# A change to a kernel

A Trainium2 kernel in raw Bass. Each change is traced through the code before it is run; then its result is given, and at the end why.

## The inputs

From the reference program:

~~~python
kernel_name = 'mk_decoder_preln_d2_seqx_r4_165c09'
~~~

The reference program's inputs, by name, type and shape:

~~~text
x: float32 [16, 128, 256]
ctx_1024: float32 [16, 128, 256]
itok_Bx1xSx1_0_63: int32 [16, 1, 128, 1]
mask_BxSxS2_bf0: bool [16, 128, 128]
L0_attn_qk: float32 [256, 256]
L0_attn_ov: float32 [256, 256]
L0_xattn_Wq: float32 [256, 256]
L0_xattn_bq: float32 [256]
L0_xattn_Wk: float32 [256, 256]
L0_xattn_bk: float32 [256]
L0_xattn_Wv: float32 [256, 256]
L0_xattn_bv: float32 [256]
L0_ffn_w_router: float32 [256, 16]
L0_ffn_b_router: float32 [16]
L0_ffn_w1: float32 [1024, 256]
L0_ffn_b1: float32 [1024]
L0_ffn_w2: float32 [256, 1024]
L0_ffn_b2: float32 [256]
L1_attn_w_qkv: float32 [768, 256]
L1_attn_b_qkv: float32 [768]
L1_attn_w_o: float32 [256, 256]
L1_attn_b_o: float32 [256]
L1_xattn_ln_q_w: float32 [256]
L1_xattn_ln_q_b: float32 [256]
L1_xattn_w_q: float32 [256, 256]
L1_xattn_b_q: float32 [256]
L1_xattn_ln_k_w: float32 [256]
L1_xattn_ln_k_b: float32 [256]
L1_xattn_w_k: float32 [256, 256]
L1_xattn_b_k: float32 [256]
L1_xattn_ln_v_w: float32 [256]
L1_xattn_ln_v_b: float32 [256]
L1_xattn_w_v: float32 [256, 256]
L1_xattn_b_v: float32 [256]
L1_xattn_ln_o_w: float32 [256]
L1_xattn_ln_o_b: float32 [256]
L1_xattn_w_o: float32 [256, 256]
L1_xattn_b_o: float32 [256]
L1_ffn_gate_weight: float32 [8, 256]
L1_ffn_w_gate: float32 [8, 128, 256]
L1_ffn_w_up: float32 [8, 128, 256]
L1_ffn_w_down: float32 [8, 256, 128]
L1_ffn_ws_gate: float32 [256, 256]
L1_ffn_ws_up: float32 [256, 256]
L1_ffn_ws_down: float32 [256, 256]
~~~

## The kernel

This version passes the check below. Parts that the changes do not touch are left out, as marked.

~~~python
from contextlib import ExitStack
import numpy as np
import concourse.bass as bass
from concourse import mybir
P = 128
F32 = mybir.dt.float32
BF16 = mybir.dt.bfloat16
F16 = mybir.dt.float16
U8 = mybir.dt.uint8
I32 = mybir.dt.int32
ALU = mybir.AluOpType
ACT = mybir.ActivationFunctionType
AX = mybir.AxisListType
B, S, D = 16, 128, 256
C = D // P
H, DH = 16, 16
PAIRS = B // 2
T = 2 * S
NB, BLOCK, TOPB = 16, 64, 4
FF = NB * BLOCK // P
E, EI, SHI = 8, 128, 256
SH = SHI // P
TOPE = 2
ROUTE_SCALE = 2.5
EPS = 1e-5
NEG = -1.0e30
VEC = {}
# ... lines 28 to 30 left out
NVEC = sum(n for _, n in VEC.values())
ROWS = {}
# ... lines 33 to 35 left out
NROW = sum(n for _, n in ROWS.values())
def program(nc, x, ctxT, ctx, tokq, tokk, mask, ident, causal, expand, vec, rows, lnb,
# ... lines 38 to 40 left out
    with stack:
        def sb(name, shape, dt=F32):
            return stack.enter_context(nc.sbuf_tensor(name, shape, dt))
        def sem(name):
            return stack.enter_context(nc.semaphore(name))
        X = sb("X", [P, B, D])
        idn = sb("idn", [P, P])
        idnb = sb("idnb", [P, P], BF16)
        caus = sb("caus", [P, P])
        expb = sb("expb", [P, FF * P], BF16)
# ... lines 51 to 56 left out
        tq = sb("tq", [P, B], I32)
        mb0 = sb("mb0", [P, B, S], BF16)
        mb1 = sb("mb1", [P, B, S], BF16)
        bq = [sb(f"bq{i}", [P, C]) for i in range(2)]
# ... lines 61 to 71 left out
        def V(name, c=0):
            o = VEC[name][0] + c
            return vecs[:, o:o + 1]
        def R(name):
            o, n = ROWS[name]
            return rws[:, o:o + n]
# ... lines 78 to 85 left out
        bank = {n: stack.enter_context(nc.psum_tensor(n, [P, 512], F32)) for n in names}
# ... lines 87 to 147 left out
        def sems(names):
            return [sem(n) for n in names.split()]
# ... lines 150 to 156 left out
            "st_done mv_done ve_done rstd_done xn_done")
        x_ready = [sem(f"x_ready{f}") for f in range(5)]
        xadd = sem("xadd")
        s_out = sem("s_out")
        mx0_done, nmx0_done, sm0_done, ri0_done = sems(
            "mx0_done nmx0_done sm0_done ri0_done")
        mx_done, pH_done, pv_done, hb_done, va_done, vrest_done, vb_done, vc_done = sems(
            "mx_done pH_done pv_done hb_done va_done vrest_done vb_done vc_done")
        xmid = sem("xmid")
        cst_done, cmv_done, cve_done, crs_done, cn_done = sems(
            "cst_done cmv_done cve_done crs_done cn_done")
        v2_done, rq_done = sems("v2_done rq_done")
        rc_done, rs_done, ro_done, rcq_done, roq_done = sems(
            "rc_done rs_done ro_done rcq_done roq_done")
        hst_done, hmv_done, hve_done, hrs_done, hn_done = sems("hst_done hmv_done hve_done hrs_done hn_done")
        lmx_done, lsh_done, le_done, top_done, tops_done, kept_done, nm_done = sems(
            "lmx_done lsh_done le_done top_done tops_done kept_done nm_done")
        sig_done, top5_done, tops5_done, den_done, kept5_done, sel_done, rden_done, comb_done = sems(
            "sig_done top5_done tops5_done den_done kept5_done sel_done rden_done comb_done")
        sg_done, hm_done = sems("sg_done hm_done")
        def least(n):
            return max(n, 0) if isinstance(n, int) else n
        def past(n):
            return n + 1
        count_reg = {}
        def apart(eng, n):
            if isinstance(n, int):
                return max(n, 0)
            if eng not in count_reg:
                count_reg[eng] = stack.enter_context(eng.register("count"))
            eng.reg_mov(count_reg[eng], n)
            eng.wait_ge(s_const, 48)
            return count_reg[eng]
        def steps(eng, body):
            body(0, 0)
            with eng.Fori(1, PAIRS - 2, 2) as t:
                body(t, 1)
                body(t + 1, 0)
            body(PAIRS - 1, 1)
        def on(t, lo, hi):
            return not isinstance(t, int) or lo <= t <= hi
        PJ_BEFORE = [(1, 1), (2, 2), (2, 1), (2, 2), (3, 4), (1, 1)]
        PJ_AFTER = [(0, 0), (0, 0), (0, 0), (1, 1), (1, 1), (0, 0)]
        PJ_AFTER_D = [(0, 0), (0, 0), (0, 0), (1, 0), (1, 0), (0, 0)]
        PJ_FOLD = 2
        def pj_base(f, b, after=PJ_AFTER):
            n = sum(PAIRS * (PJ_BEFORE[g][b] + after[g][b]) for g in range(f))
            return n + PJ_FOLD * (f >= 3)
        def pj_before(f, b, p, i, after=PJ_AFTER):
            n = pj_base(f, b, after) + PJ_BEFORE[f][b] * p + i
            if isinstance(p, int) and p == 0 and f > 0:
                n -= after[f - 1][b]
            if (f, b, i) == (4, 0, 2):
                return n + after[f][b] * (max(p - 1, 0) if isinstance(p, int) else p - 1)
            return n + after[f][b] * (max(p - 2, 0) if isinstance(p, int) else p - 2)
        def pj_after(f, b, p, i, after=PJ_AFTER):
            n = pj_base(f, b, after) + after[f][b] * p + i
            if isinstance(p, int) and p == PAIRS - 1:
                n += PJ_BEFORE[f + 1][b] if after is PJ_AFTER or (f, b) != (4, 1) else 0
            if (f, b) == (4, 0) and (not isinstance(p, int) or p + 3 <= PAIRS):
                n -= 1
            return n + PJ_BEFORE[f][b] * (min(p + 3, PAIRS) if isinstance(p, int) else p + 3)
        def dr_before(f, b, p, i):
            return pj_before(f, b, p, i, PJ_AFTER_D)
        def dr_step(f, b, p):
            done = p - 1 if not isinstance(p, int) else max(p - 1, 0)
            return pj_base(f, b, PJ_AFTER_D) + PJ_BEFORE[f][b] * (p + 1) + PJ_AFTER_D[f][b] * done
        def dr_after(f, b, p, i):
            return pj_after(f, b, p, i, PJ_AFTER_D)
        PER_PAIR = {"sc0": [1, 4, 2, 4, 4, 5], "sc1": [0, 4, 2, 4, 4, 5],
                    "tp0": [1, 4, 2, 4, 4, 5], "tp1": [1, 4, 2, 4, 4, 5],
                    "ov0": [0, 1, 0, 1, 1, 0], "ov1": [0, 1, 0, 1, 1, 0]}
        def use(f, name, p, i=0):
            return PAIRS * sum(PER_PAIR[name][:f]) + PER_PAIR[name][f] * p + i
        ATT = {1: 0, 3: 1, 4: 2}
        def group(f, p, n):
            return PAIRS * 8 * ATT[f] + 8 * p + n
        def head(g, i):
            return 8 * (i // 2) + 2 * g + i % 2
        def pair(f, p):
            return PAIRS * f + p
        def att(f, p):
            return PAIRS * ATT[f] + p
        def landed(p, r):
            return 8 * p + 16 - 8 * r
        def xadds(f, n):
            return PAIRS * (f - 2) + n
        block = stack.enter_context(nc.Block())
        def xp(p):
            return X[:, bass.ds(2 * p, 2), :]
        def xs(p, j):
            return X[:, bass.ds(2 * p + j, 1), :].rearrange("p o d -> p (o d)")
        def heads(ap):
            return ap.rearrange("p (h d) -> p h d", h=H)
        def over(ap, n):
            return ap.unsqueeze(1).to_broadcast([P, n, ap.shape[1]])
        def along(ap, n):
            return ap.unsqueeze(2).to_broadcast([P, ap.shape[1], n])
        def four(name):
            return bank[name][:, :].rearrange("p (a s) -> p a s", a=4)
        @block.sync
        def _(sp):
            sp.dma_start(X[:, 0:2, :], x[:, 0:2, :]).then_inc(s_x0, 16)
            for dst, src in ((idn, ident), (caus, causal), (vecs, vec)):
                sp.dma_start(dst[:], src).then_inc(s_const, 16)
            for dst, src in ((Wqk, w_qk), (Wov, w_ov)):
                sp.dma_start(dst[:], src).then_inc(s_w[0], 16)
            sp.dma_start(X[:, 2:B, :], x[:, 2:B, :]).then_inc(s_x1, 16)
            for dst, src in ((mask4[:], mask), (tq[:], tokq), (tk, tokk)):
                sp.dma_start(dst, src).then_inc(s_mask, 16)
            for r in two:
                sp.dma_start(cT[r][:], ctxT[:, :, r * T:(r + 1) * T]).then_inc(s_ct[r], 16)
            for dst, src in ((rws, rows), (Wq0, w_q0), (Wk0, w_k0), (Wv0, w_v0)):
                sp.dma_start(dst[:], src).then_inc(s_w[1], 16)
            for dst, src in ((Wr0[:], w_r0), (W1[:], w_1), (W2[:], w_2), (expd, expand)):
                sp.dma_start(dst, src).then_inc(s_w[2], 16)
            for dst, src in ((Wqkv, w_qkv), (Wo1, w_o1)):
                sp.dma_start(dst[:], src).then_inc(s_w[3], 16)
            for dst, src in ((Wx, w_x), (lnbs, lnb)):
                sp.dma_start(dst[:], src).then_inc(s_w[4], 16)
            for dst, src in ((Wg, w_g), (Wgate, w_gate), (Wup, w_up), (Wdown, w_down),
                             (Wsg, ws_gate), (Wsu, ws_up), (Wsd, ws_down)):
                sp.dma_start(dst[:], src).then_inc(s_w[5], 16)
            with sp.Fori(2, PAIRS - 1, 2) as p:
                for r in two:
                    sp.wait_ge(filled["pj1"], pj_before(1, 1, p + r - 2, 0) + 1)
                    sp.dma_start(cT[r][:], ctxT[:, :, bass.ds((p + r) * T, T)]).then_inc(s_ct[r], 16)
            for r in two:
                sp.wait_ge(filled["pj1"], pj_before(1, 1, PAIRS - 2 + r, 0) + 1)
                sp.dma_start(cx[r][:], ctx[:, 2 * r:2 * r + 2, :]).then_inc(s_cx[r], 16)
            with sp.Fori(2, PAIRS - 1, 2) as p:
                for r in two:
                    sp.wait_ge(cn_done, least(p + r - 1))
                    sp.dma_start(cx[r][:], ctx[:, bass.ds(2 * (p + r), 2), :]).then_inc(s_cx[r], 16)
            for p in range(PAIRS):
                sp.wait_ge(drained["tp1"], use(5, "tp1", p, 4) + 1)
                sp.dma_start(out[:, 2 * p:2 * p + 2, :], X[:, 2 * p:2 * p + 2, :]).then_inc(s_out, 16)
            sp.wait_ge(s_out, 16 * PAIRS)
        @block.tensor
        def _(pe):
            mm = nc.tensor.matmul
            def turn(f, p, r):
                pe.wait_ge(xn_done, pair(f, p) + 1)
                pe.wait_ge(drained["pj0"], least(dr_before(f, 0, p, 0)))
                turn_pair("pj0", xn[r])
            def turn_pair(name, src):
                for c in range(C):
                    for j in two:
                        o = c * T + j * S
                        last = nc.tensor.transpose(bank[name][:, o:o + S], src[:, j, c * P:(c + 1) * P], idn[:])
                last.then_inc(filled[name], 1)
            def across(name, w, act, col=0):
                for o in range(C):
                    for c in range(C):
                        last = mm(bank[name][:, o * T:(o + 1) * T], w[:, c, col + o * P:col + (o + 1) * P],
                                  act[:, c, :], start=c == 0, stop=c == C - 1)
                last.then_inc(filled[name], 1)
            def along_tokens(name, act, w, n=D, col=0):
                for j in two:
                    for c in range(C):
                        last = mm(bank[name][:, j * n:(j + 1) * n], act[:, c, j * S:(j + 1) * S],
                                  w[:, c, col:col + n], start=c == 0, stop=c == C - 1)
                last.then_inc(filled[name], 1)
            def body0(t, r):
                q = 1 - r
                if on(t, 1, PAIRS):
                    p = t - 1
                    pe.wait_ge(sm0_done, p + 1)
                    for j in two:
                        last = nc.tensor.transpose(bank["tp0"][:, j * S:(j + 1) * S], pr[q][:, j, :], idn[:])
                    last.then_inc(filled["tp0"], 1)
                if on(t, 0, PAIRS - 1):
                    pe.wait_ge(drained["pj1"], dr_before(0, 1, t, 0) + 1)
                    pe.wait_ge(drained["sc0"], least(use(0, "sc0", t)))
                    for j in two:
                        s = slice(j * S, (j + 1) * S)
                        for c in range(C):
                            last = mm(bank["sc0"][:, s], qT[r][:, c, s], xnT[r][:, c, s],
                                      start=c == 0, stop=c == C - 1)
                    last.then_inc(filled["sc0"], 1)
                if on(t, 1, PAIRS):
                    p = t - 1
                    pe.wait_ge(drained["tp0"], use(0, "tp0", p) + 1)
                    for c in range(C):
                        for j in two:
                            o = c * T + j * S
                            last = mm(bank["tp1"][:, o:o + S], xn[q][:, j, c * P:(c + 1) * P], pT[q][:, j, :],
                                      start=True, stop=True)
                    last.then_inc(filled["tp1"], 1)
                if on(t, -1, PAIRS - 2):
                    turn(0, t + 1, q)
                if on(t, 1, PAIRS):
                    pe.wait_ge(drained["tp1"], use(0, "tp1", p) + 1)
                    pe.wait_ge(x_ready[0], past(p))
                    along_tokens("ov0", cnT[q], Wov)
                if on(t, -1, PAIRS - 2):
                    p = t + 1
                    pe.wait_ge(drained["pj0"], dr_before(0, 0, p, 0) + 1)
                    pe.wait_ge(drained["pj1"], least(dr_before(0, 1, p, 0)))
                    across("pj1", Wqk, xnT[q])
            WARM = {1: 1, 3: 2, 4: 2}
            def scores(f, p, r, n, masks):
                name, j, g = f"sc{n % 2}", n // 4, n % 4
                pe.wait_ge(drained[name], least(use(f, name, p, n // 2)))
                if masks is not None:
                    mm(bank[name][:, :], idnb[:],
                       masks[:, bass.ds(2 * p + j, 1), :].to_broadcast([P, 4, S]), start=True, stop=False,
                       skip_group_check=True)
                rows32 = slice(32 * g, 32 * g + 32)
                for c in range(C):
                    last = mm(bank[name][:, c * T:(c + 1) * T], qT[r][rows32, c, j * S:(j + 1) * S],
                              kM[r][rows32, c, j, :, :], start=masks is None, stop=True,
                              skip_group_check=True)
                last.then_inc(filled[name], 1)
            def turn_probs(f, p, n):
                name = f"tp{n % 2}"
                pe.wait_ge(drained[name], use(f, name, p, n // 2))
                for i in range(WARM[f]):
                    mm(bank[name][:, :], idnb[:], mb0[:, 0:4, :], start=True, stop=True)
                pe.wait_ge(drained[f"sc{n % 2}"], use(f, f"sc{n % 2}", p, n // 2) + 1)
                for i in range(4):
                    last = nc.tensor.transpose(bank[name][:, i * S:(i + 1) * S], pr[n % 2][:, i, :], idn[:])
                last.then_inc(filled[name], 1)
            def probs_times_values(f, p, r, n):
                j, g = n // 4, n % 4
                pe.wait_ge(drained[f"tp{n % 2}"], use(f, f"tp{n % 2}", p, n // 2) + 1)
                if g == 0 and isinstance(p, int) and p == 0 and j == 0 and f != 4:
                    pe.wait_ge(x_ready[f - 1], past(PAIRS))
                if n == 0:
                    pe.wait_ge(vc_done, att(f, p) + 1)
                for i in range(4):
                    h = head(g, i)
                    o = bank[f"ov{j}"][:, h * 2 * DH:(h + 1) * 2 * DH]
                    mm(o, pH[n % 2][:, i, :], v16[r][:, j, h, 0:2, :], start=True, stop=False,
                       skip_group_check=True)
                    mm(o[:, DH:2 * DH], pH[n % 2][:, i, :], v16[r][:, j, h, 2, :], start=False, stop=False,
                       skip_group_check=True)
                    last = mm(o, pL[n % 2][:, i, :], v16[r][:, j, h, 0:2, :], start=False, stop=True,
                              skip_group_check=True)
                last.then_inc(pv_done, 1)
            def attention(f, masks, before, after, qkv, first={}, first_after={}):
                def body(t, r):
                    q = 1 - r
                    for n in range(8):
                        if n in first and on(t, -1, PAIRS - 2):
                            first[n](t + 1, q)
                        if n in first_after and on(t, 1, PAIRS):
                            first_after[n](t - 1, q)
                        if on(t, 0, PAIRS - 1):
                            if n == 0:
                                qkv(t)
                            scores(f, t, r, n, masks)
                        if n >= 2 and on(t, 0, PAIRS - 1):
                            turn_probs(f, t, n - 2)
                        if n < 2 and on(t, 1, PAIRS):
                            turn_probs(f, t - 1, n + 6)
                        if n >= 4 and on(t, 0, PAIRS - 1):
                            probs_times_values(f, t, r, n - 4)
                        if n < 4 and on(t, 1, PAIRS):
                            probs_times_values(f, t - 1, q, n + 4)
                        if n in before and on(t, -1, PAIRS - 2):
                            before[n](t + 1, q)
                        if n in after and on(t, 1, PAIRS):
                            after[n](t - 1, q)
                return body
            def project_q1(p, r):
                pe.wait_ge(drained["pj1"], least(dr_before(1, 1, p, 1)))
                across("pj1", Wq0, xnT[r])
            def project_k1(p, r):
                pe.wait_ge(s_ct[r], landed(p, r))
                pe.wait_ge(drained["pj0"], dr_before(1, 0, p, 0) + 1)
                across("pj0", Wk0, cT[r])
            def project_v1(p, r):
                pe.wait_ge(drained["pj1"], least(dr_before(1, 1, p, 0)))
                along_tokens("pj1", cT[r], Wv0)
            def ready1(p):
                for b in two:
                    pe.wait_ge(drained[f"pj{b}"], least(dr_step(1, b, p)))
            body1 = attention(1, mb0, {2: lambda p, r: turn(1, p, r), 3: project_k1, 4: project_v1, 6: project_q1},
                      {}, ready1)
            def second(p, r, j):
                if j == 0:
                    pe.wait_ge(drained["tp1"], use(2, "tp1", p, 1) + 1)
                    pe.wait_ge(x_ready[2], past(p))
                for d in range(FF):
                    last = mm(bank["ov0"][:, j * D:(j + 1) * D], hT[r][:, d, j * S:(j + 1) * S],
                              W2[:, d, :], start=d == 0, stop=d == FF - 1)
                if j == 1:
                    last.then_inc(filled["ov0"], 1)
            def body2(t, r):
                q = 1 - r
                if on(t, 1, PAIRS):
                    second(t - 1, q, 0)
                if on(t, 0, PAIRS - 1):
                    pe.wait_ge(nm_done, t + 1)
                    pe.wait_ge(drained["pj0"], dr_before(2, 0, t, 1))
                    for j in two:
                        last = nc.tensor.transpose(bank["pj0"][:, j * S:(j + 1) * S], nm[:, j, :], idn[:])
                    last.then_inc(filled["pj0"], 1)
                if on(t, 1, PAIRS):
                    second(t - 1, q, 1)
                if on(t, 0, PAIRS - 1):
                    pe.wait_ge(drained["pj0"], dr_before(2, 0, t, 1) + 1)
                for c in range(FF):
                    if c == 1 and on(t, -1, PAIRS - 2):
                        turn(2, t + 1, q)
                    if c == 3 and on(t, -1, PAIRS - 2):
                        p = t + 1
                        pe.wait_ge(drained["pj0"], dr_before(2, 0, p, 0) + 1)
                        pe.wait_ge(drained["pj1"], dr_before(2, 1, p, 0))
                        along_tokens("pj1", xnT[q], Wr0, NB)
                    if on(t, 0, PAIRS - 1):
                        name = ("sc0", "sc1", "tp0", "tp1")[c % 4]
                        pe.wait_ge(drained[name], use(2, name, t, c // 4))
                        mm(bank[name][:, 0:T], expb[:, c * P:(c + 1) * P], nmT[r][:, :], start=True, stop=False)
                        for d in range(C):
                            last = mm(bank[name][:, 0:T], W1[:, d, c * P:(c + 1) * P], xnT[r][:, d, :],
                                      start=False, stop=d == C - 1)
                        last.then_inc(filled[name], 1)
            def project_q3(p, r):
                pe.wait_ge(drained["pj1"], least(dr_before(3, 1, p, 1)))
                across("pj1", Wqkv, xnT[r], 0)
            def project_k3(p, r):
                pe.wait_ge(drained["pj0"], least(dr_before(3, 0, p, 1)))
                across("pj0", Wqkv, xnT[r], D)
            def project_v3(p, r):
                pe.wait_ge(drained["pj0"], dr_before(3, 0, p, 0) + 1)
                pe.wait_ge(drained["pj1"], least(dr_before(3, 1, p, 0)))
                pe.wait_ge(x_ready[3], least(past(p - 2)))
                along_tokens("pj1", xnT[r], Wqkv, D, 2 * D)
            def turn_heads3(p, r):
                for j in two:
                    pe.wait_ge(drained[f"ov{j}"], use(3, f"ov{j}", p) + 1)
                pe.wait_ge(drained["pj0"], least(dr_after(3, 0, p, 0)))
                turn_pair("pj0", hd[r])
            def project_out3(p, r):
                pe.wait_ge(drained["pj0"], dr_after(3, 0, p, 0) + 1)
                pe.wait_ge(drained["pj1"], least(dr_after(3, 1, p, 0)))
                pe.wait_ge(x_ready[3], past(p))
                along_tokens("pj1", hdT, Wo1)
            def ready3(p):
                for b in two:
                    pe.wait_ge(drained[f"pj{b}"], least(dr_step(3, b, p)))
            body3 = attention(3, None, {2: lambda p, r: turn(3, p, r), 3: project_k3, 4: project_v3, 6: project_q3},
                      {7: project_out3}, ready3, {}, {7: turn_heads3})
            def turn_context(p, r):
                pe.wait_ge(cn_done, p + 1)
                pe.wait_ge(drained["pj1"], least(dr_before(4, 1, p, 0)))
                pe.wait_ge(x_ready[4], least(past(p - 2)))
                turn_pair("pj1", cn[r])
            def project_k4(p, r):
                pe.wait_ge(drained["pj1"], dr_before(4, 1, p, 0) + 1)
                along_tokens("pj1", cnT[r], Wx[:, 1])
                turn(4, p, r)
            def project_q4(p, r):
                pe.wait_ge(drained["pj0"], dr_before(4, 0, p, 0) + 1)
                along_tokens("pj0", xnT[r], Wx[:, 0])
            def project_v4(p, r):
                pe.wait_ge(drained["pj1"], least(dr_before(4, 1, p, 2)))
                along_tokens("pj1", cnT[r], Wx[:, 2])
            def turn_k(p, r):
                pe.wait_ge(ro_done, p + 1)
                pe.wait_ge(drained["pj1"], least(dr_before(4, 1, p, 3)))
                turn_pair("pj1", ro[:, 1])
            def turn_q(p, r):
                pe.wait_ge(roq_done, p + 1)
                pe.wait_ge(drained["pj0"], least(dr_before(4, 0, p, 2)))
                turn_pair("pj0", ro[:, 0])
            def turn_heads4(p, r):
                pe.wait_ge(hn_done, p + 1)
                pe.wait_ge(drained["pj0"], least(dr_after(4, 0, p, 0)))
                turn_pair("pj0", hn)
            def project_out4(p, r):
                pe.wait_ge(drained["pj0"], dr_after(4, 0, p, 0) + 1)
                pe.wait_ge(drained["pj1"], least(dr_after(4, 1, p, 0)))
                pe.wait_ge(x_ready[4], past(p))
                along_tokens("pj1", hdT, Wx[:, 3])
            def ready4(p):
                for b in two:
                    pe.wait_ge(drained[f"pj{b}"], least(dr_step(4, b, p)))
            body4 = attention(4, mb1, {2: turn_context, 3: project_k4, 4: project_q4, 5: project_v4, 6: turn_k},
                      {6: turn_heads4, 7: project_out4}, ready4, {7: turn_q})
            def up(t, r, e):
                name = f"sc{e % 2}"
                if isinstance(t, int) and t == 0 and e < 2:
                    pe.wait_ge(drained[name], least(use(5, name, 0)))
                else:
                    pe.wait_ge(hm_done, least(10 * t + e - 1))
                for i, w in enumerate((Wgate, Wup) if e < E else (Wsg, Wsu)):
                    o = e * P if e < E else (e - E) * P
                    for c in range(C):
                        last = mm(bank[name][:, i * T:(i + 1) * T], w[:, c, o:o + P], xnT[r][:, c, :],
                                  start=c == 0, stop=c == C - 1)
                last.then_inc(filled[name], 1)
            def down(t, e):
                name = f"tp{e % 2}"
                pe.wait_ge(hm_done, 10 * t + e + 1)
                pe.wait_ge(drained[name], least(use(5, name, t, e // 2)))
                w = Wdown[:, e, :] if e < E else Wsd[:, e - E, :]
                for j in two:
                    last = mm(bank[name][:, j * D:(j + 1) * D], hm[e % 2][:, j * S:(j + 1) * S], w,
                              start=True, stop=True)
                last.then_inc(filled[name], 1)
            def body5(t, r):
                q = 1 - r
                if on(t, 0, PAIRS - 1):
                    pe.wait_ge(drained["pj0"], dr_before(5, 0, t, 0) + 1)
                for e in range(E + SH):
                    if on(t, 0, PAIRS - 1):
                        up(t, r, e)
                        if e >= 2:
                            down(t, e - 2)
                    if on(t, 1, PAIRS) and e < 2:
                        down(t - 1, E + SH - 2 + e)
                    if e == 4 and on(t, -1, PAIRS - 2):
                        turn(5, t + 1, q)
                    if e == 6 and on(t, -1, PAIRS - 2):
                        pe.wait_ge(drained["pj0"], dr_before(5, 0, t + 1, 0) + 1)
                        if isinstance(t, int) and t == -1:
                            pe.wait_ge(drained["pj1"], least(dr_before(5, 1, 0, 0)))
                            pe.wait_ge(x_ready[4], past(PAIRS - 1))
                        else:
                            pe.wait_ge(sig_done, t + 1)
                        along_tokens("pj1", xnT[q], Wg, E)
            pe.wait_ge(s_const, 48)
            pe.wait_ge(s_w[0], 32)
            body0(-1, 1)
            steps(pe, body0)
            pe.wait_ge(s_w[1], 64)
            body1(-1, 1)
            body0(PAIRS, 0)
            pe.wait_ge(s_mb, 1)
            pe.wait_ge(s_bf, 1)
            steps(pe, body1)
            pe.wait_ge(s_w[2], 64)
            body2(-1, 1)
            body1(PAIRS, 0)
            pe.wait_ge(s_bf, 2)
            steps(pe, body2)
            pe.wait_ge(s_w[4], 32)
            for i in range(4):
                name = f"pj{i % 2}"
                pe.wait_ge(drained[name], least(pj_base(3, i % 2, PJ_AFTER_D) - PJ_FOLD + i // 2))
                for c in range(C):
                    last = mm(bank[name][:, 0:D], lnbs[:, i, c, :], Wx[:, i, c, :], start=c == 0, stop=c == C - 1)
                last.then_inc(filled[name], 1)
            pe.wait_ge(s_w[3], 32)
            body3(-1, 1)
            body2(PAIRS, 0)
            steps(pe, body3)
            pe.wait_ge(s_folded, 4)
            body4(-1, 1)
            body3(PAIRS, 0)
            pe.wait_ge(s_mb, 2)
            pe.wait_ge(x_ready[3], past(PAIRS))
            steps(pe, body4)
            pe.wait_ge(s_w[5], 7 * 16)
            body5(-1, 1)
            pe.wait_ge(sig_done, 1)
            body4(PAIRS, 0)
            pe.wait_ge(x_ready[4], past(PAIRS))
            steps(pe, body5)
            body5(PAIRS, 0)
        @block.vector
        def _(dve):
            v = nc.vector
            def stats(src, b, m, s_b, s_m, n):
                for j in two:
                    last = v.bn_stats(b[:, j, :], src(j))
                last.then_inc(s_b, 1)
                dve.wait_ge(s_b, apart(dve, n + 1))
                for j in two:
                    last = v.bn_aggr(m[:, j, :], b[:, j, :])
                last.then_inc(s_m, 1)
            def x_stats(f, p, r):
                if f == 0:
                    dve.wait_ge(s_x0 if isinstance(p, int) and p == 0 else s_x1, 16)
                else:
                    dve.wait_ge(x_ready[f - 1], past(p + 1))
                stats(lambda j: xs(p, j), bst[r], mv[r], st_done, mv_done, pair(f, p))
            def normalise(dst, src, m, s, done):
                for j in two:
                    last = v.tensor_scalar(dst[:, j, :], src(j), m[:, j, 0:1], s[:, j:j + 1],
                                           ALU.subtract, ALU.mult)
                last.then_inc(done, 1)
            def x_norm(f, p, r):
                if f == 4:
                    dve.wait_ge(rq_done, p + 1)
                else:
                    dve.wait_ge(rstd_done, pair(f, p) + 1)
                if f == 3:
                    dve.wait_ge(xadd, least(xadds(3, p - 1)))
                normalise(xn[r], lambda j: xs(p, j), mv[r], rq[r] if f == 4 else rstd[r], xn_done)
            def body0(t, r):
                q = 1 - r
                if on(t, -1, PAIRS - 2):
                    x_stats(0, t + 1, q)
                if on(t, 0, PAIRS - 1):
                    dve.wait_ge(filled["sc0"], use(0, "sc0", t) + 1)
                    v.tensor_tensor(sh[r][:, 0:2, :], bank["sc0"][:, 0:T].rearrange("p (j s) -> p j s", j=2),
                                    over(caus[:], 2), ALU.add).then_inc(drained["sc0"], 1)
                    dve.wait_ge(drained["sc0"], use(0, "sc0", t) + 1)
                    v.tensor_reduce(mx[r][:, 0:2], sh[r][:, 0:2, :], AX.X, ALU.max).then_inc(mx0_done, 1)
                    dve.wait_ge(mx0_done, t + 1)
                    v.tensor_scalar(nmx[r][:, 0:2], mx[r][:, 0:2], -1.0 / 16.0, None, ALU.mult).then_inc(nmx0_done, 1)
                if on(t, 1, PAIRS):
                    p = t - 1
                    dve.wait_ge(sm0_done, p + 1)
                    v.reciprocal(rin[q][:, 0:2], rsum[q][:, 0:2]).then_inc(ri0_done, 1)
                if on(t, -1, PAIRS - 2):
                    if on(t, 1, PAIRS):
                        dve.wait_ge(filled["tp1"], least(use(0, "tp1", t - 1) + 1))
                    x_norm(0, t + 1, q)
                if on(t, 1, PAIRS):
                    p = t - 1
                    dve.wait_ge(ri0_done, p + 1)
                    dve.wait_ge(filled["ov0"], p + 1)
                    for j in two:
                        last = v.scalar_tensor_tensor(xs(p, j), bank["ov0"][:, j * D:(j + 1) * D],
                                                      rin[q][:, j:j + 1], xs(p, j), ALU.mult, ALU.add)
                    last.then_inc(x_ready[0], 1)
            def maxima(f, p, n):
                name = f"sc{n % 2}"
                dve.wait_ge(filled[name], use(f, name, p, n // 2) + 1)
                v.tensor_reduce(mx[n % 2][:, :], four(name), AX.X, ALU.max, negate=True).then_inc(mx_done, 1)
            def low_probs(f, p, n):
                name = f"tp{n % 2}"
                dve.wait_ge(pH_done, group(f, p, n) + 1)
                v.tensor_tensor(pL[n % 2][:], four(name), pH[n % 2][:], ALU.subtract).then_inc(drained[name], 1)
            def inverse_sums(f, p, j):
                for i in two:
                    dve.wait_ge(drained[f"sc{i}"], use(f, f"sc{i}", p, 2 * j + 1) + 1)
                v.reciprocal(rin[j][:], psum[j][:])
            def norm_heads(f, p, r, j):
                dve.wait_ge(pv_done, group(f, p, 4 * j + 4))
                v.tensor_reduce(hb[j][:], bank[f"ov{j}"][:, :].rearrange("p (h a d) -> p h d a", h=H, a=2),
                                AX.X, ALU.add).then_inc(hb_done, 1)
                dve.wait_ge(hb_done, 2 * att(f, p) + j + 1)
                v.tensor_tensor(heads(hd[r][:, j, :]), hb[j][:], along(rin[j][:], DH),
                                ALU.mult).then_inc(drained[f"ov{j}"], 1)
            def masked_keys(name, r, bias, o, done):
                src = bank[name][:, o * T:(o + 1) * T].rearrange("p (j s) -> p j s", j=2)
                for i, m in enumerate(("even", "odd")):
                    if bias:
                        last = v.tensor_scalar(kM[r][:, o, :, i, :], src, V(bias, o), V(m), ALU.add, ALU.mult)
                    else:
                        last = v.tensor_scalar(kM[r][:, o, :, i, :], src, V(m), None, ALU.mult)
                if o == C - 1:
                    last.then_inc(done, 1)
            def values(f, p, name, bias):
                dve.wait_ge(vc_done, least(att(f, p)))
                v.tensor_tensor(vf[:], bank[name][:, :].rearrange("p (j d) -> p j d", j=2), over(bias, 2),
                                ALU.add).then_inc(drained[name], 1)
            def add_to_x(name, p, done, n):
                dve.wait_ge(xadd, n)
                v.tensor_tensor(xp(p), bank[name][:, :].rearrange("p (j d) -> p j d", j=2), xp(p),
                                ALU.add).then_inc(done, 1)
            def attention(f, before, after, residual=None):
                def body(t, r):
                    q = 1 - r
                    for n in range(8):
                        if n == 0 and on(t, -1, PAIRS - 2):
                            x_stats(f, t + 1, q)
                        if on(t, 0, PAIRS - 1):
                            maxima(f, t, n)
                        if n >= 3 and on(t, 0, PAIRS - 1):
                            low_probs(f, t, n - 3)
                        if n < 3 and on(t, 1, PAIRS):
                            low_probs(f, t - 1, n + 5)
                        if n == 0 and on(t, 1, PAIRS):
                            inverse_sums(f, t - 1, 1)
                            norm_heads(f, t - 1, q, 0)
                        if n == 4 and on(t, 1, PAIRS):
                            norm_heads(f, t - 1, q, 1)
                        if n == 4 and on(t, 0, PAIRS - 1):
# ... lines 732 to 741 left out
            def keys1(p, r, o):
                dve.wait_ge(filled["pj0"], pj_before(1, 0, p, 1) + 1)
                masked_keys("pj0", r, "bk0", o, drained["pj0"])
            def vals1(p, r):
                dve.wait_ge(filled["pj1"], pj_before(1, 1, p, 0) + 1)
                values(1, p, "pj1", R("bv0"))
# ... lines 748 to 777 left out
            def keys3(p, r, o):
                dve.wait_ge(filled["pj0"], pj_before(3, 0, p, 1) + 1)
                masked_keys("pj0", r, "bk1", o, drained["pj0"])
            def vals3(p, r):
                dve.wait_ge(filled["pj1"], pj_before(3, 1, p, 0) + 1)
                values(3, p, "pj1", R("bv1"))
            def residual3(p, r):
                dve.wait_ge(filled["pj1"], pj_after(3, 1, p, 0) + 1)
                add_to_x("pj1", p, x_ready[3], xadds(3, p + 1))
            body3 = attention(3, {4: lambda p, r: keys3(p, r, 0), 5: lambda p, r: (vals3(p, r), keys3(p, r, 1))},
                              {}, residual3)
            def cs(r):
                return lambda j: cx[r][:, j, :]
            def ctx_stats(p, r):
                dve.wait_ge(s_cx[r], landed(p, r))
                stats(cs(r), cbst[r], cmv[r], cst_done, cmv_done, p)
            def ctx_norm(p, r):
                dve.wait_ge(crs_done, p + 1)
                normalise(cn[r], cs(r), cmv[r], crs[r], cn_done)
            def biased(p, i):
                dve.wait_ge(filled[f"pj{i}"], pj_before(4, i, p, 1) + 1)
                v.tensor_tensor(rt[:, i], bank[f"pj{i}"][:, :].rearrange("p (j d) -> p j d", j=2),
                                over(bias4[:, i, :], 2), ALU.add).then_inc(drained[f"pj{i}"], 1)
            def swapped(p, i):
                dve.wait_ge(drained[f"pj{i}"], dr_before(4, i, p, 1) + 1)
                src = rt[:, i].rearrange("p j (h d) -> p (j h) d", d=DH)
                dst = rs[:, i].rearrange("p j (h d) -> p (j h) d", d=DH)
                sine = over(R(("sinq", "sink")[i]), 2 * H)
                v.tensor_tensor(dst[:, :, 0:DH:2], src[:, :, 1:DH:2], sine[:, :, 0:DH:2], ALU.mult)
                return v.tensor_tensor(dst[:, :, 1:DH:2], src[:, :, 0:DH:2], sine[:, :, 1:DH:2], ALU.mult)
            def rotate_k(p, r):
                dve.wait_ge(rc_done, least(p))
                biased(p, 1)
                dve.wait_ge(ro_done, least(p))
                swapped(p, 1).then_inc(rs_done, 1)
            def rotate_q(p, r):
                biased(p, 0)
                swapped(p, 0)
                v.tensor_tensor(rc[:, 0].rearrange("p j (h d) -> p (j h) d", d=DH),
                                rt[:, 0].rearrange("p j (h d) -> p (j h) d", d=DH),
                                over(R("cosq"), 2 * H), ALU.mult).then_inc(rcq_done, 1)
            def rotated_q(p, r):
                dve.wait_ge(rcq_done, p + 1)
                v.tensor_tensor(ro[:, 0], rc[:, 0], rs[:, 0], ALU.add).then_inc(roq_done, 1)
            def vals4(p, r):
                dve.wait_ge(filled["pj1"], pj_before(4, 1, p, 2) + 1)
                values(4, p, "pj1", bias4[:, 2, :])
            def keys4(p, r, o):
                dve.wait_ge(filled["pj1"], pj_before(4, 1, p, 3) + 1)
                masked_keys("pj1", r, None, o, drained["pj1"])
            def head_stats(p, r):
                for j in two:
                    dve.wait_ge(drained[f"ov{j}"], use(4, f"ov{j}", p) + 1)
                stats(lambda j: hd[r][:, j, :], hst, hmv, hst_done, hmv_done, p)
            def head_norm(p, r):
                dve.wait_ge(hrs_done, p + 1)
                normalise(hn, lambda j: hd[r][:, j, :], hmv, hrs, hn_done)
            def residual4(p, r):
                dve.wait_ge(filled["pj1"], pj_after(4, 1, p, 0) + 1)
                add_to_x("pj1", p, x_ready[4], xadds(4, p + 1))
# ... lines 838 to 902 left out
            for i in two:
                o = VEC[f"bq{i}"][0]
                v.tensor_scalar(bq[i][:], vecs[:, o:o + C], (0.25, 0.0625)[i], None, ALU.mult)
            v.tensor_copy(idnb[:], idn[:]).then_inc(s_bf, 1)
            steps(dve, body0)
            dve.wait_ge(s_w[1], 64)
            body1(-1, 1)
            body0(PAIRS, 0)
            dve.wait_ge(s_mask, 48)
            v.tensor_scalar(mb0[:], mask8, NEG, None, ALU.mult).then_inc(s_mb, 1)
            v.tensor_tensor(mb1[:], tk, along(tq[:], S), ALU.not_equal).then_inc(s_eq, 1)
            dve.wait_ge(s_eq, 1)
# ... lines 915 to 938 left out
            def copy_out(name, dst, n, scale=1.0):
                act.wait_ge(filled[name], n + 1)
                src = bank[name][:, 0:int(np.prod(dst.shape[1:]))]
                if len(dst.shape) == 3:
                    src = src.rearrange("p (a b) -> p a b", b=dst.shape[-1])
                a(dst, src, ACT.Copy, scale=scale).then_inc(drained[name], 1)
# ... lines 945 to 961 left out
                def exps(p, n):
                    i, name = n % 2, f"sc{n % 2}"
                    act.wait_ge(mx_done, group(f, p, n) + 1)
                    act.wait_ge(filled[f"tp{i}"], least(use(f, f"tp{i}", p, n // 2)))
                    for k in range(4):
                        h = head(n % 4, k)
                        last = a(pr[i][:, k, :], bank[name][:, k * S:(k + 1) * S], ACT.Exp, bias=mx[i][:, k:k + 1],
                                 accum_out=psum[n // 4][:, h:h + 1])
                    last.then_inc(drained[name], 1)
                def high_probs(p, n):
                    name = f"tp{n % 2}"
                    act.wait_ge(pv_done, least(group(f, p, n) - 1))
                    act.wait_ge(filled[name], use(f, name, p, n // 2) + 1)
                    a(pH[n % 2][:], four(name), ACT.Copy).then_inc(pH_done, 1)
                def value_part(i, p, r, src):
                    ready, done = ((drained[vbank], va_done), (vrest_done, vb_done))[i]
                    act.wait_ge(ready, vcount(p) if i == 0 else att(f, p) + 1)
                    a(v16[r][:, :, :, i, :].rearrange("p j h d -> p (j h) d"),
                      src[:].rearrange("p j (h d) -> p (j h) d", d=DH), ACT.Copy).then_inc(done, 1)
# ... lines 981 to 1002 left out
            def queries(f, i):
                def part(p, r):
                    act.wait_ge(filled["pj1"], pj_before(f, 1, p, 1) + 1)
                    for o in range(C):
                        last = a(qT[r][:, o, :], bank["pj1"][:, o * T:(o + 1) * T], ACT.Identity,
                                 bias=bq[i][:, o:o + 1], scale=(0.25, 0.0625)[i])
                    last.then_inc(drained["pj1"], 1)
                return part
# ... lines 1011 to 1081 left out
            def inverse(m, e, dst, s_in, s_mid, s_out_, n):
                pool.wait_ge(s_in, apart(pool, n + 1))
                g.tensor_scalar(e[:], m[:, :, 1:2].rearrange("p j o -> p (j o)"), EPS, None, ALU.add).then_inc(s_mid, 1)
                pool.wait_ge(s_mid, apart(pool, n + 1))
                g.tensor_tensor(dst[:], e[:], mhalf[:, 0:2], ALU.pow).then_inc(s_out_, 1)
            def x_inverse(f, p, r):
                inverse(mv[r], ve[r], rstd[r], mv_done, ve_done, rstd_done, pair(f, p))
            def body0(t, r):
                if on(t, -1, PAIRS - 2):
                    x_inverse(0, t + 1, 1 - r)
            def parts(r, i):
                return v16[r][:, :, :, i, :].rearrange("p j h d -> p (j h) d")
            def by_head(ap):
                return ap.rearrange("p j (h d) -> p (j h) d", d=DH)
            def value_rest(f, p, r):
                pool.wait_ge(va_done, apart(pool, att(f, p) + 1))
                g.tensor_tensor(by_head(vrest[:]), by_head(vf[:]), parts(r, 0), ALU.subtract).then_inc(vrest_done, 1)
            def value_last(f, p, r):
                pool.wait_ge(vb_done, apart(pool, att(f, p) + 1))
                g.tensor_tensor(parts(r, 2), by_head(vrest[:]), parts(r, 1), ALU.subtract).then_inc(vc_done, 1)
            def body1(t, r):
                q = 1 - r
                if on(t, -1, PAIRS - 2):
                    x_inverse(1, t + 1, q)
                if on(t, 1, PAIRS):
                    for j in two:
                        pool.wait_ge(drained[f"ov{j}"], apart(pool, use(1, f"ov{j}", t - 1) + 1))
                    g.tensor_tensor(xp(t - 1), xp(t - 1), hd[q][:], ALU.add).then_inc(x_ready[1], 1)
                if on(t, -1, PAIRS - 2):
                    value_rest(1, t + 1, q)
                    value_last(1, t + 1, q)
            def body2(t, r):
                if on(t, -1, PAIRS - 2):
                    x_inverse(2, t + 1, 1 - r)
                    pool.wait_ge(xn_done, apart(pool, pair(2, t + 1) + 1))
                    g.tensor_tensor(xp(t + 1), xp(t + 1), over(R("b2"), 2), ALU.add).then_inc(xadd, 1)
            def body3(t, r):
                q = 1 - r
                p = t + 1
                if on(t, -1, PAIRS - 2):
                    x_inverse(3, p, q)
                    pool.wait_ge(xn_done, apart(pool, pair(3, p) + 1))
                    g.tensor_tensor(xp(p), xp(p), xn[q][:], ALU.add).then_inc(xmid, 1)
                    pool.wait_ge(xmid, apart(pool, p + 1))
                    g.tensor_tensor(xp(p), xp(p), over(R("bo1"), 2), ALU.add).then_inc(xadd, 1)
                if on(t, -1, PAIRS - 2):
                    value_rest(3, p, q)
                    value_last(3, p, q)
# ... lines 1130 to 1161 left out
            def body5(t, r):
                if on(t, -1, PAIRS - 2):
                    x_inverse(5, t + 1, 1 - r)
# ... lines 1165 to 1188 left out
def kernel(**inputs):
# ... lines 1190 to 1192 left out
    def tok(a):
        return a.transpose(1, 0, 2)
    def chunks(w):
        return w.reshape(-1, P, w.shape[1]).transpose(1, 0, 2)
    def cols(a):
        return a.reshape(-1, P).T
    def rep(a):
        return np.broadcast_to(a.reshape(1, -1), (P, a.size))
# ... lines 1201 to 1204 left out
    def angles(pos):
        return np.repeat((pos[:, None] * inv[None, :]).astype(one), 2, axis=1).astype(np.float64)
# ... lines 1207 to 1242 left out
    for name, a in arrays.items():
        a = np.ascontiguousarray(a)
        feed[f"in_{name}"] = a
        args[name] = nc.dram_tensor(f"in_{name}", a.shape, mybir.dt.from_np(a.dtype), kind="ExternalInput").ap()
    args["out"] = nc.dram_tensor("out_x", (P, B, D), F32, kind="ExternalOutput").ap()
# ... lines 1248 to 1251 left out
~~~

## The check

Each version is built for the chip and then run in the instruction-level simulator with its race detector on. The run must end, and the outputs must be finite and agree with the reference within bounds. A version can fail by a data race, a semaphore race, a deadlock, NaN or inf, wrong values, a read of memory that it has not written, or a refusal by the build. The simulator fills memory that was never written with NaN and refuses most reads of bytes that still belong to an earlier tile.

## Change 1, to the kernel above

~~~diff
--- before.py
+++ after.py
@@ -528,6 +528,8 @@
                 turn_pair("pj0", hn)
             def project_out4(p, r):
                 pe.wait_ge(drained["pj0"], dr_after(4, 0, p, 0) + 1)
+                for i in range(4):
+                    mm(bank["pj0"][:, :], idnb[:], mb0[:, 0:4, :], start=True, stop=True)
                 pe.wait_ge(drained["pj1"], least(dr_after(4, 1, p, 0)))
                 pe.wait_ge(x_ready[4], past(p))
                 along_tokens("pj1", hdT, Wx[:, 3])
~~~

### Trace

1. The diff has one hunk, in `project_out4` of `block.tensor`. After the wait on `drained["pj0"]` and before the waits on `drained["pj1"]` and `x_ready[4]`, it adds four matmuls with `idnb[:]` stationary and `mb0[:, 0:4, :]` moving, writing all of `bank["pj0"][:, :]` with start and stop true. No `then_inc` is added and no wait is removed. `project_out4` is called as `after[7]` of `body4`.

2. Operands first. `idnb` is [128,128] BF16, and `mb0[:, 0:4, :]` is 4 x 128 = 512 BF16 columns. The output is [128,512] F32, which is 2048 bytes, one bank. The same form stands in `turn_probs`: `mm(bank[name][:, :], idnb[:], mb0[:, 0:4, :], start=True, stop=True)`.
   The PE waits for `s_bf` and `s_mb` >= 1 before `steps(pe, body1)`, so both operands are written long before phase 4. The second `s_mb` increment belongs to `mb1`, and no printed line rewrites `mb0`. The operands are legal and written.

3. Counts: `filled["pj0"]` and `drained["pj0"]` gain no increment, so no later count shifts and nothing waits longer. There is no new deadlock and no semaphore race from the added lines.

4. Which fill of pj0 is the newest when the added matmuls run? The dicts of `body4` are `{6: turn_heads4, 7: project_out4}` for `after` and `{7: turn_q}` for `first`. In `attention`, `if n in first and on(t, -1, PAIRS - 2)` stands at the top of trip n, and `after[n](t - 1, q)` at the bottom.
   A middle trip therefore issues turn_heads4(t-1) at the end of n=6, then turn_q(t+1) at the start of n=7, then scores, turn_probs and probs_times_values, then project_out4(t-1). `turn_q` ends in `turn_pair("pj0", ro[:, 0])`, so pj0 holds the transposed queries of pair t+1 by then, not the heads.

5. Numbers for t=1. `pj_base(4,0)` is 8*(1+2+2+3) + 8*1 + 2 = 74.
   Heads of pair 0: `pj_after(4,0,0,0)` = 74 + 0 - 1 + 3*3 = 82, so their drain is the 83rd. `turn_q(2)`: `dr_before(4,0,2,2)` = 74 + 6 + 2 + 1 = 83, so it waits for 83 and its own drain is the 84th.
   `project_out4(0)` waits for `dr_after(4,0,0,0) + 1` = 83. That wait was already met before `turn_q(2)` filled the bank. The needed value for an empty bank is 84.

6. Does another PE wait between `turn_q` and the added matmuls cover the 84th drain? `scores(4,t,r,7)` waits on drained sc1 for the exps of n=5, `turn_probs(t,5)` on tp1 and sc1, and `probs_times_values(t,3)` on drained tp1. None names pj0.
   Those drains belong to n=5 and n=3 work. The scores of n=5 were filled before `turn_q`, and the low part of n=3 needs `turn_probs(t,3)` and `probs_times_values(t,1)`, both issued at n=5. Their printed inputs do not depend on the fill of `turn_q`. The waits on `drained["pj1"]` and `x_ready[4]` come after the added lines and cannot help.

7. Could the reader's queue order still close it? The lines that copy pj0's queries into `qT` in phase 4 are left out. The count shows that a drain for that fill exists: the next pj0 writer, `turn(4, p, r)`, waits through `dr_before(4,0,p,0)`. Closing it would require the reader to take the copy ahead of work that those drains show done, although the queries arrive only at PE trip n=7. No printed line shows that order.

8. Consequence: the TensorE write with start true overwrites all 512 columns of pj0 while the drain of `turn_q` is reading or still to read. The Trainium skill's PSUM page says that two engines on one bank and quadrant at once collide, and that the hardware does not arbitrate. If the write lands first, `qT` of pair t+1 would get mask values, so wrong values are a second symptom.

9. First and last trips. At t=0 `after` is skipped. For t=1 to 6 the overlap repeats: p = 0 to 5. At t=7, `turn_q` is skipped; `pj_after(4,0,6,0)` = 74+6+24 = 104, the wait is 105, and the heads are the last pj0 fill. At t=8, p=7: 74+7+24+1 = 106 and the wait is 107, after `turn(5,0)`. Both are clean.

10. Forecast: the operands and semaphores hold, but in six of eight pairs the new writes to pj0 are not ordered after the drain of `turn_q`. The race detector should report the unordered PE write against that read before any value comparison.

Verdict before the run: it fails with a data race (chance of passing: 4 in 100).

### Result

The version failed with a data race.

~~~text
PsumBankConflict: PSUM bank conflict (core 0): PE WRITE(pj0) and the earlier Activation READ(pj0) both use PSUM bank 0, partitions 0-31, and nothing orders them: the earlier instruction is Activation instruction #951 and engine PE is only synchronized with Activation instructions through #949.
Prior Instruction I-8249 : ACT Activation wait:S[filled_pj0]>=R[Activation_tmp_8246] out=[dt.float32@qT0_set:[[512, 128], [1, 512]]] in=[dt.float32@pj0_set:[[512, 128], [1, 512]], 0, 0.25, 0] func=ActivationFunctionType.Copy  update:S[drained_pj0]++1
Current Instruction I-3244 :  PE Matmult wait:S[drained_pj0]>=R[PE_tmp_3241] out=[dt.float32@pj0_set:[[512, 128], [1, 512]]] in=[dt.bfloat16@mb0_set:[[2048, 128], [1, 512]], dt.bfloat16@idnb_set:[[128, 128], [1, 128]]] start_tensor_calc=True stop_tensor_calc=True tile_size=(128, 128) tile_position=(0, 0) 
~~~

## Trying a fix

Steps 4 and 5 found it: Activation #951 copies `pj0` into `qT0` after `turn_q`, while PE is synchronized only through #949. A repair must supply a bank free at that point: `pj1`, after both its waits, since `along_tokens` overwrites all its columns next anyway.

~~~diff
--- before.py
+++ after.py
@@ -529,8 +529,8 @@
             def project_out4(p, r):
                 pe.wait_ge(drained["pj0"], dr_after(4, 0, p, 0) + 1)
-                for i in range(4):
-                    mm(bank["pj0"][:, :], idnb[:], mb0[:, 0:4, :], start=True, stop=True)
                 pe.wait_ge(drained["pj1"], least(dr_after(4, 1, p, 0)))
                 pe.wait_ge(x_ready[4], past(p))
+                for i in range(4):
+                    mm(bank["pj1"][:, :], idnb[:], mb0[:, 0:4, :], start=True, stop=True)
                 along_tokens("pj1", hdT, Wx[:, 3])
             def ready4(p):
~~~

The four matmuls now write the same 512 columns that `along_tokens` writes, behind the same waits, so every earlier reader of `pj1` is already covered. The projection restarts each half with `start` true, and its increment comes last, so no count moves. The remaining risk is a left-out rewrite of `mb0` before the late call for the last pair; `turn_probs` reads `mb0` in the same phase, which makes that small. Chance of passing: 95 in 100.

The patched version passed the check.

The run confirms that the moved writes are ordered on `pj1`; it was in the simulator, not on a chip. The patch cures the fault and adds no wait. The try's "must supply a bank free at that point" is too strict: a wait that covers the drain of the fill by `turn_q` would also order the fillers on `pj0` (not run). All four fillers stay, but they no longer run ahead of the waits on `drained["pj1"]` and `x_ready[4]`, so that overlap is given up. The fillers in `turn_probs` already wait for their own bank's drain and need no mending.

## Why change 1 failed

The rule, from the message and the Trainium skill's PSUM page, is that two engines must be ordered on one bank and quadrant. Before the change `project_out4` wrote only `pj1`, so a count that covered just `hdT` sufficed.

A chip could be harmed too: the page says that the hardware does not arbitrate, and that colliding readers mostly get wrong data. An early write would also replace the queries (not run).

The trace in hindsight. The forecast was right. Steps 4 and 5 decided it: `turn_q` precedes `project_out4`, and the wait stops one drain short.

Step 5 is false in "8*(1+2+2+3) + 8*1 + 2 = 74": `PJ_BEFORE[3]` is (2, 2), so the base is 56 + 8 + 2 = 66. Its 82, 83 and 84 become 74, 75 and 76; the gap of one stands.

Steps 6 and 9 carry the error: the "84th drain" of step 6 is the 76th, "= 104, the wait is 105" is 96 and 97, and "= 106 and the wait is 107" is 98 and 99.

Step 7 rested on the left-out reader; the message names it, an Activation copy, and confirms that nothing orders it. Step 8's wrong values were not run. The patched version keeps the writes and passes with them on `pj1`.

To carry over. When filler matmuls are added to a software-pipelined PSUM bank, check that the waits before them cover, directly or through something ordered after it, the other engine's last read of the newest fill issued before them, not merely the fill whose data that function uses.
